# A change to a kernel

A Trainium2 kernel in raw Bass. Each change is traced through the code before it is run; then its result is given, and at the end why.

## The inputs

The reference program's inputs, by name, type and shape:

~~~text
L0_attn_x: float32 [1, 1024, 256]
L0_attn_wq: float32 [256, 256]
L0_attn_wk: float32 [256, 256]
L0_attn_wv: float32 [256, 256]
L0_attn_wo: float32 [256, 256]
L0_ffn_gate_weight: float32 [64, 256]
L0_ffn_w_gate: float32 [64, 256, 96]
L0_ffn_w_up: float32 [64, 256, 96]
L0_ffn_w_down: float32 [64, 96, 256]
~~~

## The kernel

This version passes the check below. Parts that the changes do not touch are left out, as marked.

~~~python
from contextlib import ExitStack
import concourse.bass as bass
from concourse import mybir
F32 = mybir.dt.float32
F32R = mybir.dt.float32r
BF16 = mybir.dt.bfloat16
I32 = mybir.dt.int32
U32 = mybir.dt.uint32
ALU = mybir.AluOpType
ACT = mybir.ActivationFunctionType
AX = mybir.AxisListType
P = 128
N = 1024
D = 256
NT = N // P
DC = D // P
H = 16
DK = D // H
HG = 4
G = H // HG
VW = 32
E = 64
K = 8
I = 96
ROW = D + 1 + 2 * K
TOK, EXP, WGT = D, D + 1, D + 1 + K
W_ROW = DC * 2 * I + D
MASKED = -1.0e30
TAKEN = -3.0e38
EPS = 1e-5
LN_BATCHES = (0, 2, 5, NT)
PAIRS = N * K
U = 8
FIRST = 2
STEPS = -(-(PAIRS // P + E - 1 - FIRST) // U)
MIN_STEPS = -(-(E - FIRST) // U)
TILES = STEPS * U + U
NY = 4
QUARTERS = 4
BOUNDED = "the tables are made with first slots clamped to PAIRS and experts to E - 1"
B_BANKS, PV_BANK, A_BANKS = (0, 1, 2), 3, (5, 6, 7)
HALF = N // 2
CT = NT // 2
AHEAD = HG * 12
FIRST_STEPS = 6
OUT_START = 12
NEG_LAG = 2
STAGE_DMAS = 5
SLOTS = 3
def a_units(i):
    width = (i + 1) * P
    return [(0, width)] if width <= 512 else [(0, 512), (512, width - 512)]
def halves(kt):
    return [(max(kt * P, lo), lo + HALF) for lo in (0, HALF) if kt * P < lo + HALF]
def attention_order():
    stream = []
    for g in range(G):
        tiles = list(reversed(range(NT)))
        if g == 0:
            tiles = tiles[CT:] + tiles[:CT]
        for n, i in enumerate(tiles):
            for j in range(HG):
                stream.append((i + 1, [("max", g, i, j, u) for u in range(len(a_units(i)))]))
                if j == NEG_LAG and n == CT:
                    stream.append((0, [("neg", g, tiles[0] // CT)]))
                if j == NEG_LAG and n == 0 and g > 1:
                    stream.append((0, [("neg", g - 1, 0)]))
        if g in (0, G - 1):
            stream.append((0, [("neg", g, tiles[-1] // CT)]))
    group_work = HG * NT * (NT + 1) // 2
    at, taken = {}, 0
    for g in range(-1, G + 1):
        weight = [step + 1 + (step or (NT if g > 0 else 0)) for step in range(NT)]
        for step in range(NT):
            for j in range(HG):
                here = at[(g, step, j)] = []
                if step == 1 and j == HG - 1 and g >= 1:
                    here += [("post", g - 1, q) for q in range(2)]
                if (g, step, j) == (1, 7, 3):
                    here.append(("table",))
                if g == G - 1 and step * HG + j >= OUT_START:
                    n = step * HG + j - OUT_START
                    here += [("att", n)] if n < NT else []
                    here += [("out", n - 1)] if 1 <= n <= NT else []
                if g < 0:
                    first = HG * CT * (CT + 1) // 2
                    share = first * (j + 1) // HG if step == 0 else \
                        first + (group_work + AHEAD - first) * min(step, FIRST_STEPS) // FIRST_STEPS
                else:
                    share = group_work * (g + 1) + AHEAD + group_work * (
                        sum(weight[:step]) * HG + weight[step] * (j + 1)) // (sum(weight) * HG)
                while stream and (taken < share or stream[0][0] == 0):
                    work, units = stream.pop(0)
                    taken += work
                    here += units
    return at
def wait_turn(eng, semaphore, value):
    if not isinstance(value, int) or value > 0:
        eng.wait_ge(semaphore, value)
def build(nc, x, cos, sin, w_in, w_out, w_gu, w_down, out):
    ctx = ExitStack()
    with ctx:
        def sb(name, shape, dt=F32):
            return ctx.enter_context(nc.sbuf_tensor(name, shape, dt))
        def sem(name):
            return ctx.enter_context(nc.semaphore(name))
        def dram(name, shape, dt=F32):
            return nc.dram_tensor(name, shape, dt).ap()
        WIN = 3 * D + E
        qk_parts = dram("qk_parts", [2 * D, 2, N])
        slots = dram("slots", [PAIRS + P, ROW])
        y_acc = [dram(f"y_acc{j}", [N + P, D]) for j in range(NY)]
        x_sb = sb("x_sb", [P, NT, D])
        rows = sb("rows", [P, NT, ROW])
        w_out_sb = sb("w_out_sb", [P, DC, D])
        ident = sb("ident", [P, P])
        ones = sb("ones", [P, P])
        ident_b = sb("ident_b", [P, P], BF16)
        ones_b = sb("ones_b", [P, P], BF16)
        zero_b = sb("zero_b", [P, P], BF16)
        before_b = sb("before_b", [P, P], BF16)
        mask_kq = sb("mask_kq", [P, P], BF16)
        mask_qk = sb("mask_qk", [P, 512], BF16)
        zero = sb("zero", [P, 3 * D])
        part = sb("part", [P, 2])
        stats = sb("stats", [P, NT, 6])
        moments = sb("moments", [P, NT, 2])
        rstd = sb("rstd", [P, NT])
        var_eps = sb("var_eps", [P, NT])
        minus_half = sb("minus_half", [P, NT])
        v_aug = sb("v_aug", [P, NT, H, VW])
        qz = [sb(f"qz{b}", [P, 2, HG, HALF], F32R) for b in range(SLOTS - 1)]
        kz = [sb(f"kz{b}", [P, 2, HG, HALF], F32R) for b in range(SLOTS - 1)]
        mx = sb("mx", [P, 2, 2, HG, CT])
        mx_low = sb("mx_low", [P, 2, HG, CT])
        neg_hi = sb("neg_hi", [HG * CT, 2, 2, P], F32R)
        neg_lo = sb("neg_lo", [HG * CT, 2, 2, P], F32R)
        probs = sb("probs", [P, 2, HG, N])
        att_raw = sb("att_raw", [P, N])
        rec = sb("rec", [P, 4, HG])
        att = sb("att", [P, NT, D])
        logits = sb("logits", [P, NT, E])
        top_v = sb("top_v", [P, NT, K])
        top_i = sb("top_i", [P, NT, K], U32)
        replaced = sb("replaced", [P, NT, E])
        chosen = sb("chosen", [P, NT, E], BF16)
        top_d = sb("top_d", [P, NT, K])
        top_e = sb("top_e", [P, NT, K])
        top_s = sb("top_s", [P, NT])
        top_r = sb("top_r", [P, NT])
        slot_map = replaced
        slot_f = sb("slot_f", [P, NT, K])
        slot_i = sb("slot_i", [P, NT, K], I32)
        tok_i = sb("tok_i", [P, NT], I32)
        cnt = sb("cnt", [P, E])
        end_e = sb("end_e", [P, E])
        base_e = sb("base_e", [P, E])
        n_i = sb("n_i", [P, 2, E], I32)
        n_e = sb("n_e", [P, E])
        t_end = sb("t_end", [P, E])
        t_beg = sb("t_beg", [P, E])
        shift_e = sb("shift_e", [P, E])
        is_le = sb("is_le", [P, 2, E])
        hot = sb("hot", [P, E])
        junk_e = sb("junk_e", [P, 2, E])
        col = sb("col", [P, 6])
        spread = sb("spread", [P, 3, P])
        tile_e = sb("tile_e", [1, TILES], I32)
        tile_row = sb("tile_row", [1, 2 * TILES], I32)
        tile_exp = sb("tile_exp", [P, TILES])
        tile_out = sb("tile_out", [P, TILES])
        steps_f = sb("steps_f", [P, 1], I32)
        steps_i = sb("steps_i", [P, 1], I32)
        def part_of(flat, n, width, rows_=P):
            return flat[0:rows_, n * width:(n + 1) * width]
        v_flat = v_aug[:, :, :, :].rearrange("p t h c -> p (t h c)")
        probs_flat = probs[:, :, :, :].rearrange("p b h n -> p (b h n)")
        att_flat = att[:, :, :].rearrange("p t d -> p (t d)")
        attT = probs_flat[:, U * W_ROW:U * W_ROW + N]
        attT_first = rows[:, :, :].rearrange("p t r -> p (t r)")[:, 0:N]
        xg = [part_of(v_flat[:, NT * H * VW - U * ROW:NT * H * VW], u, ROW) for u in range(U)]
        w_all = [part_of(probs_flat, u, W_ROW) for u in range(U)]
        wgu = [w[:, 0:DC * 2 * I] for w in w_all]
        wdn = [w[0:I, DC * 2 * I:W_ROW] for w in w_all]
        y_sb = [part_of(att_raw, u, D) for u in range(NY)]
        xgT = [part_of(att_flat, u, D) for u in range(2)]
        th = [part_of(att_flat, 4 + u, P, I) for u in range(2)]
        sg = [part_of(att_flat, 6 + u, P, I) for u in range(2)]
        hidden_sb = sb("hidden_sb", [I, 2 * P])
        hh = [hidden_sb[:, u * P:(u + 1) * P] for u in range(2)]
        w_junk = [sb(f"w_junk{u}", [P, K]) for u in range(NY)]
        w_slot = [sb(f"w_slot{u}", [P, 1]) for u in range(NY)]
        dst = [sb(f"dst{u}", [P, 1], I32) for u in range(NY)]
        front = ExitStack()
        def front_sb(name, shape, dt=F32):
            return front.enter_context(nc.sbuf_tensor(name, shape, dt))
        cos_sb = front_sb("cos_sb", [P, NT, DK])
        sin_sb = front_sb("sin_sb", [P, NT, DK])
        w_in_sb = front_sb("w_in_sb", [P, DC, WIN])
        xnT = front_sb("xnT", [P, DC, N])
        rope_c = front_sb("rope_c", [P, 2, 2 * D])
        rope_s = front_sb("rope_s", [P, 2, 2 * D])
        qk_rot = front_sb("qk_rot", [P, 2, 2 * D])
        part_hi = front_sb("part_hi", [P, 2, 4 * P], F32R)
        part_lo = front_sb("part_lo", [P, 2, 4 * P], F32R)
        front.close()
        qz.append(sb("qz2", [P, 2, HG, HALF], F32R))
        kz.append(sb("kz2", [P, 2, HG, HALF], F32R))
        ps = ctx.enter_context(nc.psum_tensor("ps", [P, 8, 512], F32))
        s_x = [sem(f"x_loaded{t}") for t in range(NT)]
        s_wqk = sem("qk_weights_loaded")
        s_w = sem("weights_loaded")
        s_rope_tab = sem("rope_tables_loaded")
        s_const = sem("constants_ready")
        s_pchain = sem("pool_chain")
        s_vchain = sem("vector_chain")
        s_zero = sem("zeros_ready")
        s_clear = [sem(f"spare_rows_set{b}") for b in range(SLOTS)]
        s_zeroed = sem("scratch_zeroed")
        s_var = sem("variances_ready")
        s_rstd = sem("rstd_ready")
        s_ident = sem("identity_ready")
        s_xn = sem("rows_normalised")
        s_xT = sem("rows_transposed")
        s_xTe = sem("xnT_ready")
# ... lines 226 to 247 left out
        s_op = sem("out_projected")
        s_res = sem("residual_ready")
        s_resd = sem("residual_stored")
        s_chosen = sem("chosen_ready")
        s_d = sem("top_differences")
        s_e = sem("top_exponentials")
        s_route = sem("rows_complete")
        s_cnt = sem("counts_made")
        s_smap = sem("counts_used")
        s_sloti = sem("slot_numbers")
        s_scat = sem("rows_scattered")
        s_spread = sem("tile_columns")
        s_table = sem("tile_tables")
        s_xg = [sem(f"tile_rows{u}") for u in range(U)]
        s_wt = [sem(f"tile_gate_up_loaded{u}") for u in range(U)]
        s_wd = [sem(f"tile_down_loaded{u}") for u in range(U)]
        s_T = sem("tile_transposed")
        s_Te = sem("tile_xT_ready")
        s_gu = sem("tile_gate_up")
        s_th = sem("tile_tanh")
        s_sg = sem("tile_silu")
        s_h = sem("tile_hidden")
        s_dn = sem("tile_down")
        s_meta = sem("tile_destinations")
        s_y = sem("tile_result")
        s_add = [sem(f"tile_added{u}") for u in range(NY)]
        s_yl = [sem(f"results_loaded{k}") for k in range(NY - 1)]
        s_yq = [sem(f"last_results_loaded{q}") for q in range(QUARTERS)]
        s_turn = sem("tile_may_be_added")
        s_fin = sem("buffer_summed")
        s_out = sem("stored")
        CONSTS = 9
        a_at = attention_order()
        a_order = [unit for units in a_at.values() for unit in units]
        a_no = {unit: n for n, unit in enumerate(a_order)}
        neg_order = [unit[1:] for unit in a_order if unit[0] == "neg"]
        def a_bank(unit):
            return ps[:, A_BANKS[a_no[unit] % len(A_BANKS)], :]
        b_order = [(g, kt, j, lo) for g in range(G) for kt in reversed(range(NT)) for j in range(HG)
                   for lo, _ in halves(kt)]
        b_numbers = {unit: n for n, unit in enumerate(b_order)}
        def b_no(g, kt, j, lo=None):
            return b_numbers[(g, kt, j, halves(kt)[-1][0] if lo is None else lo)]
        def head_rows(tile, g, j, tile_no, rows_):
            c, t = divmod(tile_no, CT)
            return tile[g % SLOTS][0:rows_, c, j, t * P:(t + 1) * P]
        def sum_buf(k):
            j = NY - 1 - k
            return probs[:, j // 2, 2 * (j % 2):2 * (j % 2) + 2, :].rearrange("p a (t d) -> p (a t) d", d=D)
        def additions(more, j):
            return more * (16 * U // NY) + 16 * (U // NY + (j < FIRST))
        def quarter(q):
            return slice(q * NT // QUARTERS, (q + 1) * NT // QUARTERS)
        block = ctx.enter_context(nc.Block())
        @block.sync
        def _(sp):
            xv = x.rearrange("(t p) d -> t p d", p=P)
            w_in_rows = w_in.rearrange("(c p) n -> p c n", p=P)
            for t in range(NT):
                sp.dma_start(x_sb[:, t, :], xv[t]).then_inc(s_x[t], 16)
                if t == 1:
                    sp.dma_start(w_in_sb[:, :, 0:2 * D], w_in_rows[:, :, 0:2 * D]).then_inc(s_wqk, 16)
            sp.dma_start(w_in_sb[:, :, 2 * D:WIN], w_in_rows[:, :, 2 * D:WIN]).then_inc(s_w, 16)
            sp.dma_start(w_out_sb[:, :, :], w_out.rearrange("(c p) n -> p c n", p=P)).then_inc(s_w, 16)
            def clear_rows(b):
                sp.wait_ge(s_zero, 2)
                for tile, lo, hi, src in ((qz, 64, P, zero), (kz, 64, 96, zero), (kz, 96, 98, ones), (kz, 98, P, zero)):
                    sp.dma_start(tile[b][lo:hi].bitcast(F32).rearrange("p c h (a n) -> p (c h a) n", n=P),
                                 src[lo:hi, 0:P].rearrange("p (a n) -> p a n", a=1)
                                 .to_broadcast([hi - lo, HG * NT, P])).then_inc(s_clear[b], 16)
            def zero_scratch():
                for j in range(NY):
                    for r in range(0, N + P, 3 * P):
                        sp.dma_start(y_acc[j][r:r + 3 * P, :].rearrange("(p a) d -> p (a d)", a=3),
                                     zero[:, :]).then_inc(s_zeroed, 16)
                sp.dma_start(slots[PAIRS:PAIRS + P, :], zero[:, 0:ROW]).then_inc(s_zeroed, 16)
            def store_parts(t):
                for w, (tile, ready) in enumerate(((part_hi, s_hi), (part_lo, s_lo))):
                    sp.wait_ge(ready, t + 1)
                    sp.dma_start(qk_parts[:, w, :].rearrange("(b p) n -> p b n", p=P)[:, :, t * P:(t + 1) * P],
                                 tile[:, t % 2, :].bitcast(F32).rearrange("p (b n) -> p b n", n=P),
                                 ).then_inc(s_parts[t % 2], 16)
            def stage_k(g, c):
                f, n = D + g * HG * DK, slice(c * HALF, (c + 1) * HALF)
                parts = qk_parts[f:f + HG * DK, :, n]
                for r, step, src in ((0, 1, parts), (32, 2, parts[:, 1:2]), (33, 2, parts[:, 0:1])):
                    sp.dma_start(kz[g % SLOTS][r:r // 32 * 32 + 32:step, c, :, :].bitcast(F32),
                                 src.rearrange("(j f) w n -> (f w) j n", j=HG)).then_inc(s_staged[g % SLOTS][c], 16)
            def stage_q(g, c):
                f, n = g * HG * DK, slice(c * HALF, (c + 1) * HALF)
                for r in (0, 32):
                    sp.dma_start(qz[g % SLOTS][r:r + 2 * DK, c, :, :].bitcast(F32),
                                 qk_parts[f:f + HG * DK, :, n].rearrange("(j f) w n -> (f w) j n", j=HG),
                                 ).then_inc(s_staged[g % SLOTS][c], 16)
            def stage(g, c):
                stage_k(g, c)
                stage_q(g, c)
            def place_negmax(g, c):
                sp.wait_ge(s_neg, neg_order.index((g, c)) + 1)
                sp.wait_ge(s_clear[g % SLOTS], 16 * 4)
                for r, src in ((96, neg_hi), (97, neg_lo)):
                    sp.dma_start(qz[g % SLOTS][r:r + 1, c, :, :].bitcast(F32).rearrange("o h (i q) -> o (h i) q", q=P),
                                 src[:, g % 2, c, :].bitcast(F32)).then_inc(s_negd[g % SLOTS][c], 16)
            sp.wait_ge(s_w, 32)
            clear_rows(0)
            for t in range(NT):
                store_parts(t)
                if t == CT:
                    for b in range(2):
                        sp.wait_ge(s_parts[b], 16 * CT)
                    stage(0, 0)
            for b in range(2):
                sp.wait_ge(s_parts[b], 16 * NT)
            stage(0, 1)
            stage(1, 1)
            stage(1, 0)
            clear_rows(1)
            place_negmax(0, 0)
            sp.wait_ge(s_vlog, NT)
            clear_rows(2)
            stage(2, 1)
            stage(2, 0)
            place_negmax(0, 1)
            zero_scratch()
            for g, c in neg_order[2:]:
                if (g, c) == (2, 1):
                    sp.wait_ge(s_bp, b_no(0, 0, HG - 1) + 1)
                    stage(3, 1)
                    stage(3, 0)
                place_negmax(g, c)
            sp.wait_ge(s_table, 1)
            sp.wait_ge(s_scat, 16 * NT * K)
            more = sp.value_load(steps_i[0:1, 0:1], min_val=MIN_STEPS - 1, max_val=STEPS - 1)
            def numbers(turn):
                _, v = nc.values_load_multi_w_load_instructions(
                    tile_row[0:1, bass.ds(turn * (2 * U), 2 * U)], engines=[mybir.EngineType.SP],
                    min_val=0, max_val=PAIRS, skip_runtime_bounds_check_because=BOUNDED)
                return [(v[2 * u], nc.s_assert_within(v[2 * u + 1], 0, E - 1,
                                                      skip_runtime_bounds_check_because=BOUNDED)) for u in range(U)]
            def load_rows(first, u):
                sp.dma_start(xg[u], slots[bass.ds(first, P), :]).then_inc(s_xg[u], 16)
            def load_weights(expert, u):
                sp.dma_start(wgu[u], w_gu[bass.ds(expert, 1), :, :].rearrange("a p i -> (a p) i")).then_inc(s_wt[u], 16)
            first_tiles = numbers(0)
            done = -(-U * ROW // (H * VW))
            sp.wait_ge(s_pv, (G - 1) * NT + done)
            for u, (first, _) in enumerate(first_tiles):
                load_rows(first, u)
            for u, (_, expert) in enumerate(first_tiles):
                if u == 0:
                    sp.wait_ge(s_pv, G * NT - 1)
                if u == HG * N // W_ROW:
                    sp.wait_ge(s_pv, G * NT)
                load_weights(expert, u)
                sp.dma_start(wdn[u], w_down[bass.ds(expert, 1), :, :].rearrange("a i d -> (a i) d")).then_inc(s_wd[u], 16)
            sp.wait_ge(s_zeroed, 16 * (3 * NY + 1))
            sp.wait_ge(s_res, NT // 2)
            sp.dma_start(y_acc[0][0:N, :].rearrange("(t p) d -> p t d", p=P), x_sb[:, :, :]).then_inc(s_resd, 16)
            with sp.Fori(0, STEPS) as s:
                with sp.If(s <= more):
                    for u, (first, expert) in enumerate(numbers(s + 1)):
                        last = s * U + u
                        sp.wait_ge(s_T, last + 1)
                        sp.wait_ge(s_meta, last + 1)
                        load_rows(first, u)
                        sp.wait_ge(s_gu, last + 1)
                        load_weights(expert, u)
            for u in range(U):
                sp.wait_ge(s_xg[u], more * 16 + 32)
                sp.wait_ge(s_wt[u], more * 16 + 32)
                sp.wait_ge(s_wd[u], more * 16 + 32)
            yv = [y_acc[j][0:N, :].rearrange("(t p) d -> p t d", p=P) for j in range(NY)]
            for k in range(NY):
                j = (FIRST + k) % NY
                sp.wait_ge(s_add[j], additions(more, j))
                if k < NY - 1:
                    sp.dma_start(sum_buf(k), yv[j]).then_inc(s_yl[k], 16)
                if k == 0:
                    sp.wait_ge(s_dn, more * U + U + FIRST)
            for q in range(QUARTERS):
                sp.dma_start(sum_buf(NY - 1)[:, quarter(q), :], yv[j][:, quarter(q), :]).then_inc(s_yq[q], 16)
            for q in range(QUARTERS):
                sp.wait_ge(s_fin, q + 1)
                sp.dma_start(out.rearrange("(t p) d -> p t d", p=P)[:, quarter(q), :],
                             sum_buf(0)[:, quarter(q), :]).then_inc(s_out, 16)
            sp.wait_ge(s_resd, 16)
            sp.wait_ge(s_out, 16 * QUARTERS)
        @block.gpsimd
        def _(pool):
            chained = [0]
            def link(ins):
                chained[0] += 1
                ins.then_inc(s_pchain, 1)
                pool.wait_ge(s_pchain, chained[0])
            link(pool.memset(ident[:, :], 0.0))
            pool.affine_select(out=ident[:, :], in_=ident[:, :], compare_op=ALU.not_equal, fill=1.0, base=0,
                               pattern=[[-1, P]], channel_multiplier=1).then_inc(s_ident, 1)
            pool.memset(zero[:, :], 0.0).then_inc(s_zero, 1)
            pool.memset(ones[:, :], 1.0).then_inc(s_zero, 1)
            link(pool.memset(minus_half[:, :], -0.5))
            for lo, hi in zip(LN_BATCHES, LN_BATCHES[1:]):
                pool.wait_ge(s_var, hi)
                pool.tensor_tensor(rstd[:, lo:hi], var_eps[:, lo:hi], minus_half[:, lo:hi], ALU.pow).then_inc(s_rstd, 1)
            def constants(n):
                if n == 0:
                    link(pool.memset(ident_b[:, :], 0.0))
                    pool.affine_select(out=ident_b[:, :], in_=ident_b[:, :], compare_op=ALU.not_equal, fill=1.0, base=0,
                                       pattern=[[-1, P]], channel_multiplier=1).then_inc(s_const, 1)
                    pool.memset(ones_b[:, :], 1.0).then_inc(s_const, 1)
                    pool.memset(zero_b[:, :], 0.0).then_inc(s_const, 1)
                if n == 1:
                    link(pool.memset(before_b[:, :], 1.0))
                    pool.affine_select(out=before_b[:, :], in_=before_b[:, :], compare_op=ALU.is_gt, fill=0.0, base=0,
                                       pattern=[[1, P]], channel_multiplier=-1).then_inc(s_const, 1)
                if n == 2:
                    link(pool.memset(mask_kq[:, :], 0.0))
                    pool.affine_select(out=mask_kq[:, :], in_=mask_kq[:, :], compare_op=ALU.is_ge, fill=MASKED, base=0,
                                       pattern=[[1, P]], channel_multiplier=-1).then_inc(s_const, 1)
                if n == 3:
                    link(pool.memset(mask_qk[:, :], 0.0))
                    pool.affine_select(out=mask_qk[:, :], in_=mask_qk[:, :], compare_op=ALU.is_ge, fill=MASKED,
                                       base=HALF - P, pattern=[[-1, HALF]], channel_multiplier=1).then_inc(s_const, 1)
                if n == 4:
                    pool.iota(tok_i[:, :], [[P, NT]], base=0, channel_multiplier=1).then_inc(s_const, 1)
                    pool.iota(part[:, :], [[N, 2]], base=0, channel_multiplier=1,
                              allow_small_or_imprecise_dtypes=True).then_inc(s_const, 1)
                if n == 5:
                    link(pool.memset(v_aug[:, :, :, DK:VW], 0.0))
                    pool.memset(v_aug[:, :, :, DK:DK + 1], 1.0).then_inc(s_const, 1)
            for t in range(NT):
                pool.wait_ge(s_rope, 3 * (t + 1))
                if t >= 2:
                    pool.wait_ge(s_qkT, t - 1)
                pool.tensor_tensor(qk_rot[:, t % 2, :], rope_c[:, t % 2, :], rope_s[:, t % 2, :],
                                   ALU.add).then_inc(s_rot, 1)
                constants(t)
            pool.wait_ge(s_route, 1)
            pool.wait_ge(s_sloti, 1)
            for t in range(NT):
                for k in range(K):
                    pool.indirect_dma_start(slots[:, :], bass.IndirectOffsetOnAxis(ap=slot_i[:, t, k:k + 1], axis=0),
                                            rows[:, t, :], None).then_inc(s_scat, 16)
            pool.wait_ge(s_resd, 16)
            pool.wait_ge(s_zeroed, 16 * (3 * NY + 1))
            def add(n, u, before):
                pool.wait_ge(s_y, n + 1)
                wait_turn(pool, s_add[u], 16 * before)
                pool.sem_inc(s_turn, 1)
                pool.indirect_dma_start(y_acc[u][:, :], bass.IndirectOffsetOnAxis(ap=dst[u][:, 0:1], axis=0),
                                        y_sb[u], None, compute_op=ALU.add).then_inc(s_add[u], 16)
            more = pool.value_load(steps_i[0:1, 0:1], min_val=MIN_STEPS - 1, max_val=STEPS - 1)
            def step(s):
                for u in range(FIRST, U + FIRST):
                    add(s * U + u, u % NY, s * (U // NY) + u // NY)
            for n in range(FIRST):
                add(n, n, 0)
            step(0)
            with pool.Fori(1, STEPS) as s:
                with pool.If(s <= more):
                    step(s)
        @block.scalar
        def _(act):
            act.dma_start(cos_sb[:, :, :], cos).then_inc(s_rope_tab, 16)
            act.dma_start(sin_sb[:, :, :], sin).then_inc(s_rope_tab, 16)
            def xT_out(t):
                act.wait_ge(s_xT, t + 1)
                act.activation(xnT[:, :, t * P:(t + 1) * P],
                               ps[:, t % 2, 0:DC * P].rearrange("p (c n) -> p c n", n=P), ACT.Copy).then_inc(s_xTe, 1)
            def v_out(t):
                act.wait_ge(s_projv, t + 1)
                act.activation(v_aug[:, t, :, 0:DK], ps[:, t % 2, 0:D].rearrange("p (h c) -> p h c", c=DK), ACT.Copy)
                act.activation(logits[:, t, :], ps[:, t % 2, D:D + E], ACT.Copy).then_inc(s_vlog, 1)
            def hi_out(t):
                act.wait_ge(s_qkT, t + 1)
                if t >= 2:
                    act.wait_ge(s_parts[t % 2], 32 * (t // 2))
                act.activation(part_hi[:, t % 2, :], ps[:, 6 + t % 2, :], ACT.Copy).then_inc(s_hi, 1)
            xT_out(0)
            for t in range(NT):
                if t + 1 < NT:
                    xT_out(t + 1)
                if t >= 1:
                    hi_out(t - 1)
            v_out(0)
            v_out(1)
            hi_out(NT - 1)
            for t in range(2, NT):
                v_out(t)
            def exps(g, step, j):
                kt = NT - 1 - step
                if step >= 2 or g > 0:
                    act.wait_ge(s_pv, g * NT + step - 1)
                for lo, hi in halves(kt):
                    n = b_no(g, kt, j, lo)
                    act.wait_ge(s_bp, n + 1)
                    act.activation(probs[:, step % 2, j, lo:hi],
                                   ps[:, B_BANKS[n % len(B_BANKS)], lo % HALF:(hi - 1) % HALF + 1],
                                   ACT.Exp, scale=DK ** -0.5).then_inc(s_be, 1)
            def att_out(g):
                act.wait_ge(s_pv, (g + 1) * NT)
                if g >= 1:
                    act.wait_ge(s_ap, a_no[("post", g - 1, 1)] + 1)
                act.activation(att_raw[:, :], ps[:, PV_BANK:PV_BANK + 2, :].rearrange("p a b -> p (a b)"),
                               ACT.Copy).then_inc(s_acc, 1)
            for g in range(G):
                for step in range(NT):
                    for j in range(HG):
                        exps(g, step, j)
                    if g == 0 and step == 0:
                        act.wait_ge(s_d, 1)
                        act.activation(top_e[:, :, :], top_d[:, :, :], ACT.Exp).then_inc(s_e, 1)
                    if g > 0 and step == 0:
                        att_out(g - 1)
            att_out(G - 1)
            act.wait_ge(s_table, 1)
            more = act.value_load(steps_i[0:1, 0:1], min_val=MIN_STEPS - 1, max_val=STEPS - 1)
            def experts(turn):
                return nc.values_load_multi_w_load_instructions(
                    tile_e[0:1, bass.ds(turn * U, U)], engines=[mybir.EngineType.Activation],
                    min_val=0, max_val=E - 1, skip_runtime_bounds_check_because=BOUNDED)[1]
            def load_down(expert, u):
                act.dma_start(wdn[u], w_down[bass.ds(expert, 1), :, :].rearrange("a i d -> (a i) d")).then_inc(s_wd[u], 16)
            for q in range(2):
                act.wait_ge(s_aT, q + 1)
                act.activation(attT[:, q * HALF:(q + 1) * HALF], ps[:, q, :], ACT.Copy).then_inc(s_aTe, 1)
            def tanh(n, b):
                act.wait_ge(s_gu, n + 1)
                wait_turn(act, s_h, n - 1)
                act.activation(th[b], ps[0:I, 2 + b, 0:P], ACT.Tanh, scale=0.5).then_inc(s_th, 1)
            def result(n, u, b, added):
                act.wait_ge(s_dn, n + 1)
                act.wait_ge(s_meta, n + 1)
                wait_turn(act, s_add[u], 16 * added)
                act.activation(y_sb[u], ps[:, 4 + b, 0:D], ACT.Copy, scale=w_slot[u][:, 0:1]).then_inc(s_y, 1)
            def step(s):
                later = experts(s + 1)
                for u in range(FIRST, U + FIRST):
                    n = s * U + u
                    tanh(n, u % 2)
                    result(n - 1, (u - 1) % NY, (u - 1) % 2, s * (U // NY) + (u - 1) // NY)
                    load_down(later[u - FIRST], u - FIRST)
            tanh(0, 0)
            for n in range(1, FIRST):
                tanh(n, n)
                result(n - 1, n - 1, n - 1, 0)
            step(0)
            with act.Fori(1, STEPS) as s:
                with act.If(s <= more):
                    step(s)
            result(more * U + U + FIRST - 1, FIRST - 1, FIRST - 1, more * (U // NY) + U // NY)
        @block.tensor
        def _(pe):
            def x_transpose(t):
                pe.wait_ge(s_xn, t + 1)
                if t >= 2:
                    pe.wait_ge(s_xTe, t - 1)
                for c in range(DC):
                    last = pe.transpose(ps[:, t % 2, c * P:(c + 1) * P], rows[:, t, c * P:(c + 1) * P], ident[:, :])
                last.then_inc(s_xT, 1)
            def project(t):
                pe.wait_ge(s_xTe, t + 1)
                if t >= 2:
                    pe.wait_ge(s_rope, 3 * (t - 1))
                for c in range(DC):
                    last = pe.matmul(ps[:, 2 + t % 2, 0:2 * D], xnT[:, c, t * P:(t + 1) * P],
                                     w_in_sb[:, c, 0:2 * D], start=(c == 0), stop=(c == DC - 1))
                last.then_inc(s_proj, 1)
            def project_v(t):
                if t >= 2:
                    pe.wait_ge(s_vlog, t - 1)
                else:
                    pe.wait_ge(s_xTe, NT)
                for c in range(DC):
                    last = pe.matmul(ps[:, t % 2, 0:WIN - 2 * D], xnT[:, c, t * P:(t + 1) * P],
                                     w_in_sb[:, c, 2 * D:WIN], start=(c == 0), stop=(c == DC - 1))
                last.then_inc(s_projv, 1)
            def qk_transpose(t):
                pe.wait_ge(s_rot, t + 1)
                if t >= 2:
                    pe.wait_ge(s_lo, t - 1)
                for b in range(4):
                    last = pe.transpose(ps[:, 6 + t % 2, b * P:(b + 1) * P], qk_rot[:, t % 2, b * P:(b + 1) * P],
                                        ident[:, :])
                last.then_inc(s_qkT, 1)
            pe.wait_ge(s_ident, 1)
            x_transpose(0)
            pe.wait_ge(s_wqk, 16)
            for t in range(NT):
                if t + 1 < NT:
                    x_transpose(t + 1)
                project(t)
                if t >= 1:
                    qk_transpose(t - 1)
            pe.wait_ge(s_w, 32)
            project_v(0)
            project_v(1)
            qk_transpose(NT - 1)
            pe.wait_ge(s_const, CONSTS)
            pe.wait_ge(s_lo, NT)
            def counts():
                pe.wait_ge(s_chosen, 1)
                for t in range(NT):
                    pe.matmul(ps[:, 3, 0:E], ones_b[:, :], chosen[:, t, :], start=(t == 0), stop=(t == NT - 1))
                for t in range(NT):
                    for s in range(t + 1):
                        last = pe.matmul(ps[:, 4, t * E:(t + 1) * E], before_b[:, :] if s == t else ones_b[:, :],
                                         chosen[:, s, :], start=(s == 0), stop=(s == t))
                last.then_inc(s_cnt, 1)
            def a_free(unit):
                n = a_no[unit]
                if n >= len(A_BANKS):
                    pe.wait_ge(s_ad, n - len(A_BANKS) + 1)
                return a_bank(unit)
            def max_scores(g, i, j, u):
                lo, width = a_units(i)[u]
                if (j, u) == (0, 0):
                    for c in range(1 if g == 0 and i < CT else 2):
                        pe.wait_ge(s_staged[g % SLOTS][c], 16 * STAGE_DMAS * (g // SLOTS + 1))
                    pe.wait_ge(s_clear[g % SLOTS], 16 * 4)
                bank = a_free(("max", g, i, j, u))
                pe.matmul(bank[:, 0:width], head_rows(qz, g, j, i, 96), kz[g % SLOTS][0:96, lo // HALF, j, 0:width],
                          start=True, stop=True).then_inc(s_ap, 1)
            def neg_transpose(g, c):
                bank = a_free(("neg", g, c))
                if c == 1:
                    pe.wait_ge(s_mx, g + 1)
                else:
                    pe.wait_ge(s_ad, a_no[("max", g, 0, HG - 1, 0)] + 1)
                pe.transpose(bank[0:HG * CT, 0:P], mx[:, g % 2, c, :, :].rearrange("p h i -> p (h i)"),
                             ident[:, :]).then_inc(s_ap, 1)
            def scores(g, kt, j):
                for lo, hi in halves(kt):
                    n = b_no(g, kt, j, lo)
                    if n >= len(B_BANKS):
                        pe.wait_ge(s_be, n - len(B_BANKS) + 1)
                    a, b = lo % HALF, (hi - 1) % HALF + 1
                    bank = ps[:, B_BANKS[n % len(B_BANKS)], :]
                    last = pe.matmul(bank[:, a:b], head_rows(kz, g, j, kt, P), qz[g % SLOTS][:, lo // HALF, j, a:b],
# ... lines 686 to 709 left out
            def post(g, q):
                bank = a_free(("post", g, q))
                pe.wait_ge(s_acc, g + 1)
                for t in range(4):
                    last = pe.transpose(bank[:, t * P:(t + 1) * P], att_raw[:, (4 * q + t) * P:(4 * q + t + 1) * P],
                                        ident[:, :])
                last.then_inc(s_ap, 1)
            def spread_columns():
                bank = a_free(("table",))
                pe.wait_ge(s_spread, 1)
                pe.matmul(bank[:, 0:3 * P], ones[:, :], spread[:, :, :].rearrange("p a b -> p (a b)"),
                          start=True, stop=True).then_inc(s_ap, 1)
            def att_transpose(t):
                bank = a_free(("att", t))
                pe.wait_ge(s_att, 4)
                pe.transpose(bank[:, 0:P], att[:, t, 0:P], ident[:, :]).then_inc(s_ap, 1)
            def out_first(t):
                bank = a_free(("out", t))
                pe.wait_ge(s_ad, a_no[("att", t)] + 1)
                pe.matmul(bank[:, 0:D], attT_first[:, t * P:(t + 1) * P], w_out_sb[:, 0, :],
                          start=True, stop=True).then_inc(s_ap, 1)
# ... lines 731 to 771 left out
            def transpose_rows(n, u, b, turn):
                pe.wait_ge(s_xg[u], 16 * turn + 16)
                wait_turn(pe, s_Te, n - 1)
                for c in range(DC):
                    last = pe.transpose(ps[:, b, c * P:(c + 1) * P], xg[u][:, c * P:(c + 1) * P], ident[:, :])
                last.then_inc(s_T, 1)
            def gate_up(n, u, b, turn):
                pe.wait_ge(s_Te, n + 1)
                pe.wait_ge(s_wt[u], 16 * turn + 16)
                wait_turn(pe, s_h, n - 1)
                for w in range(2):
                    for c in range(DC):
                        last = pe.matmul(ps[0:I, 2 + b, w * P:(w + 1) * P], wgu[u][:, (2 * c + w) * I:(2 * c + w + 1) * I],
                                         xgT[b][:, c * P:(c + 1) * P], start=(c == 0), stop=(c == DC - 1))
                last.then_inc(s_gu, 1)
            def down(n, u, b, turn):
                pe.wait_ge(s_h, n + 1)
                pe.wait_ge(s_wd[u], 16 * turn + 16)
                pe.matmul(ps[:, 4 + b, 0:D], hh[b], wdn[u], start=True, stop=True).then_inc(s_dn, 1)
            def step(s):
                for u in range(FIRST, U + FIRST):
                    n = s * U + u
                    gate_up(n, u % U, u % 2, s + u // U)
                    transpose_rows(n + 2, (u + 2) % U, u % 2, s + (u + 2) // U)
                    down(n - 1, (u - 1) % U, (u - 1) % 2, s + (u - 1) // U)
                    wait_turn(pe, s_y, n - 1)
# ... lines 798 to 811 left out
        def _(dve):
            chained = [0]
            def link(ins):
                chained[0] += 1
                ins.then_inc(s_vchain, 1)
                dve.wait_ge(s_vchain, chained[0])
            def measure(t):
                dve.wait_ge(s_x[t], 16)
                link(dve.bn_stats(stats[:, t, :], x_sb[:, t, :]))
                link(dve.bn_aggr(moments[:, t, :], stats[:, t, :]))
                dve.tensor_scalar(var_eps[:, t:t + 1], moments[:, t, 1:2], EPS, None, ALU.add).then_inc(s_var, 1)
            def normalise(t):
                dve.wait_ge(s_rstd, sum(t >= border for border in LN_BATCHES))
                dve.tensor_scalar(rows[:, t, 0:D], x_sb[:, t, :], moments[:, t, 0:1], rstd[:, t:t + 1],
                                  ALU.subtract, ALU.mult).then_inc(s_xn, 1)
            def rotate(t):
# ... lines 828 to 832 left out
                def table(tab):
                    return tab[:, t, :].rearrange("p (a c) -> p a c", a=1).to_broadcast([P, heads, DK])
# ... lines 835 to 839 left out
            def lo_out(t):
                dve.wait_ge(s_hi, t + 1)
                if t >= 2:
                    dve.wait_ge(s_parts[t % 2], 32 * (t // 2))
                dve.tensor_tensor(part_lo[:, t % 2, :], ps[:, 6 + t % 2, :], part_hi[:, t % 2, :].bitcast(F32),
                                  ALU.subtract).then_inc(s_lo, 1)
# ... lines 846 to 860 left out
            def choose():
# ... lines 862 to 870 left out
                dve.tensor_tensor(top_d[:, :, :], top_v[:, :, :], top_v[:, :, 0:1].to_broadcast([P, NT, K]),
                                  ALU.subtract).then_inc(s_d, 1)
                dve.tensor_copy(rows[:, :, EXP:EXP + K], top_i[:, :, :])
                link(dve.tensor_copy(rows[:, :, TOK:TOK + 1], tok_i[:, :].rearrange("p (t a) -> p t a", a=1)))
            def count_and_map():
                dve.wait_ge(s_cnt, 1)
# ... lines 877 to 888 left out
            def weights():
                dve.wait_ge(s_e, 1)
                link(dve.tensor_reduce(top_s[:, :], top_e[:, :, :], AX.X, ALU.add))
                link(dve.reciprocal(top_r[:, :], top_s[:, :]))
                dve.scalar_tensor_tensor(rows[:, :, WGT:WGT + K], top_e[:, :, :], 0.5,
                                         top_r[:, :].rearrange("p (t a) -> p t a", a=1).to_broadcast([P, NT, K]),
                                         ALU.mult, ALU.mult).then_inc(s_route, 1)
            def tile_counts():
                link(dve.tensor_scalar(n_i[:, 0, :], cnt[:, :], float(P - 1), None, ALU.add))
                link(dve.tensor_scalar(n_i[:, 1, :], n_i[:, 0, :], P.bit_length() - 1, None, ALU.arith_shift_right))
                link(dve.tensor_scalar(n_e[:, :], n_i[:, 1, :], 1.0, None, ALU.max))
                link(dve.tensor_tensor_scan(t_end[:, :], ones[:, 0:E], n_e[:, :], 0.0, ALU.mult, ALU.add))
            def tile_ranges():
                dve.tensor_scalar(steps_f[:, :], t_end[:, E - 1:E], float(-FIRST - 1), None, ALU.add)
                link(dve.tensor_tensor(t_beg[:, :], t_end[:, :], n_e[:, :], ALU.subtract))
                dve.tensor_scalar(steps_i[:, :], steps_f[:, :], U.bit_length() - 1, None, ALU.arith_shift_right)
                dve.scalar_tensor_tensor(shift_e[:, :], t_beg[:, :], -float(P), base_e[:, :], ALU.mult, ALU.add)
                dve.tensor_scalar(is_le[:, 0, :], t_beg[:, :], part[:, 0:1], None, ALU.is_le)
                link(dve.tensor_scalar(is_le[:, 1, :], t_end[:, :], part[:, 0:1], None, ALU.is_le))
            def tile_experts():
                dve.tensor_reduce(col[:, 0:1], is_le[:, 1, :], AX.X, ALU.add)
                link(dve.tensor_tensor(hot[:, :], is_le[:, 0, :], is_le[:, 1, :], ALU.subtract))
                dve.tensor_tensor_reduce(junk_e[:, 0, :], hot[:, :], shift_e[:, :], 1.0, 0.0, ALU.mult, ALU.add,
                                         col[:, 1:2])
                link(dve.tensor_tensor_reduce(junk_e[:, 1, :], hot[:, :], end_e[:, :], 1.0, 0.0, ALU.mult, ALU.add,
                                              col[:, 2:3]))
            def tile_columns():
                dve.tensor_scalar(col[:, 3:4], col[:, 0:1], float(E - 1), None, ALU.min)
                link(dve.scalar_tensor_tensor(col[:, 4:5], part[:, 0:1], float(P), col[:, 1:2], ALU.mult, ALU.add))
                link(dve.tensor_scalar(col[:, 4:5], col[:, 4:5], float(PAIRS), None, ALU.min))
                link(dve.tensor_tensor(col[:, 5:6], col[:, 2:3], col[:, 4:5], ALU.subtract))
                for a, c in enumerate((4, 3, 5)):
                    last = dve.tensor_scalar(spread[:, a, :], ident[:, :], col[:, c:c + 1], None, ALU.mult)
                last.then_inc(s_spread, 1)
# ... lines 923 to 952 left out
            def use_neg(g, c):
                unit = ("neg", g, c)
                dve.wait_ge(s_ap, a_no[unit] + 1)
                bank = a_bank(unit)[0:HG * CT, 0:P]
                link(dve.tensor_scalar(neg_hi[:, g % 2, c, :], bank, -1.0, None, ALU.mult))
                dve.scalar_tensor_tensor(neg_lo[:, g % 2, c, :], bank, -1.0, neg_hi[:, g % 2, c, :].bitcast(F32),
                                         ALU.mult, ALU.subtract).then_inc(s_neg, 1)
                dve.wait_ge(s_neg, neg_order.index((g, c)) + 1)
                dve.sem_inc(s_ad, 1)
            def use_post(g, q):
                unit = ("post", g, q)
                dve.wait_ge(s_ap, a_no[unit] + 1)
                bank = a_bank(unit).rearrange("p (t h c) -> p t h c", h=HG, c=VW)
                link(dve.reciprocal(rec[:, :, :].rearrange("p t (h a) -> p t h a", a=1), bank[:, :, :, DK:DK + 1]))
                dve.tensor_tensor(
                    att[:, 4 * q:4 * q + 4, g * HG * DK:(g + 1) * HG * DK].rearrange("p t (h c) -> p t h c", c=DK),
                    bank[:, :, :, 0:DK],
                    rec[:, :, :].rearrange("p t (h a) -> p t h a", a=1).to_broadcast([P, 4, HG, DK]),
                    ALU.mult).then_inc(s_att, 1)
                dve.wait_ge(s_att, 2 * g + q + 1)
                dve.sem_inc(s_ad, 1)
            def use_att(t):
                unit = ("att", t)
                if t == 0:
                    dve.wait_ge(s_scat, 16 * NT * K)
                dve.wait_ge(s_ap, a_no[unit] + 1)
                dve.tensor_copy(attT_first[:, t * P:(t + 1) * P], a_bank(unit)[:, 0:P]).then_inc(s_ad, 1)
            def use_out(t):
                unit = ("out", t)
                dve.wait_ge(s_ap, a_no[unit] + 1)
                dve.tensor_tensor(x_sb[:, t, :], a_bank(unit)[:, 0:D], x_sb[:, t, :], ALU.add).then_inc(s_ad, 1)
# ... lines 984 to 1005 left out
            def meta(n, u, y, turn, added):
                dve.wait_ge(s_xg[u], 16 * turn + 16)
                wait_turn(dve, s_add[y], 16 * added)
                dve.scalar_tensor_tensor(w_junk[y][:, :], xg[u][:, EXP:EXP + K], tile_exp[:, bass.ds(n, 1)],
                                         xg[u][:, WGT:WGT + K], ALU.is_equal, ALU.mult, accum_out=w_slot[y][:, 0:1])
                dve.tensor_tensor(dst[y][:, 0:1], xg[u][:, TOK:TOK + 1], tile_out[:, bass.ds(n, 1)],
                                  ALU.max).then_inc(s_meta, 1)
            def rows_out(n, b):
                dve.wait_ge(s_T, n + 1)
                wait_turn(dve, s_gu, n - 1)
                dve.tensor_copy(xgT[b], ps[:, b, 0:DC * P]).then_inc(s_Te, 1)
            def hidden(n, b):
                dve.wait_ge(s_th, n + 1)
                dve.scalar_tensor_tensor(sg[b], th[b], 1.0, ps[0:I, 2 + b, 0:P],
                                         ALU.add, ALU.mult).then_inc(s_sg, 1)
                dve.wait_ge(s_sg, n + 1)
                wait_turn(dve, s_dn, n - 1)
                dve.tensor_tensor(hh[b], sg[b], ps[0:I, 2 + b, P:2 * P], ALU.mult).then_inc(s_h, 1)
            def step(s):
                for u in range(FIRST, U + FIRST):
                    n = s * U + u
                    rows_out(n + 2, u % 2)
                    hidden(n, u % 2)
                    meta(n, u % U, u % NY, s + u // U, s * (U // NY) + u // NY)
# ... lines 1030 to 1047 left out
def kernel(**inputs):
# ... lines 1049 to 1055 left out
    sin = np.repeat(np.sin(ang), 2, axis=1).astype(f32) * np.tile(np.array([-1, 1], f32), DK // 2)
    def by_tile(a):
        return np.ascontiguousarray(a.reshape(NT, P, DK).transpose(1, 0, 2))
# ... lines 1059 to 1068 left out
    args = [nc.dram_tensor(k, v.shape, mybir.dt.from_np(v.dtype), kind="ExternalInput").ap() for k, v in arrays.items()]
    out = nc.dram_tensor("out", (N, D), F32, kind="ExternalOutput").ap()
# ... lines 1071 to 1074 left out
~~~

## The check

Each version is built for the chip and then run in the instruction-level simulator with its race detector on. The run must end, and the outputs must be finite and agree with the reference within bounds. A version can fail by a data race, a semaphore race, a deadlock, NaN or inf, wrong values, a read of memory that it has not written, or a refusal by the build. The simulator fills memory that was never written with NaN and refuses most reads of bytes that still belong to an earlier tile. The race detector takes semaphore waits and drains, with what follows from them, as order. Queue order serves between TensorE's matmuls and transposes, except in the row-tile case below; on another engine it does not order a compute instruction's write after an earlier compute instruction's read, whatever the distance. It also counts as data races, when nothing orders them, two engines on one PSUM bank and 32-partition quadrant, reads included; two matmuls from different row tiles of one tiling mode into one bank and quadrant; and two Pool instructions in which different Q7 cores both read or both write the same 16 partitions, the cores being counted from each operand's start partition. A wait on an engine's compute instruction covers its earlier compute instructions. Most reads of SBUF or PSUM bytes last written under another tensor's name are refused, padding included.

## Change 1, to the kernel above

~~~diff
--- before.py
+++ after.py
@@ -22,7 +22,7 @@
 E = 64
 K = 8
 I = 96
-ROW = D + 1 + 2 * K
+ROW = 320
 TOK, EXP, WGT = D, D + 1, D + 1 + K
 W_ROW = DC * 2 * I + D
 MASKED = -1.0e30
@@ -445,6 +445,7 @@
             pool.memset(zero[:, :], 0.0).then_inc(s_zero, 1)
             pool.memset(ones[:, :], 1.0).then_inc(s_zero, 1)
             link(pool.memset(minus_half[:, :], -0.5))
+            pool.memset(rows[:, :, WGT + K:ROW], 0.0).then_inc(s_zero, 1)
             for lo, hi in zip(LN_BATCHES, LN_BATCHES[1:]):
                 pool.wait_ge(s_var, hi)
                 pool.tensor_tensor(rstd[:, lo:hi], var_eps[:, lo:hi], minus_half[:, lo:hi], ALU.pow).then_inc(s_rstd, 1)
@@ -482,6 +483,7 @@
                                    ALU.add).then_inc(s_rot, 1)
                 constants(t)
             pool.wait_ge(s_route, 1)
+            pool.wait_ge(s_zero, 3)
             pool.wait_ge(s_sloti, 1)
             for t in range(NT):
                 for k in range(K):
~~~

### Trace

1. The hunks.
   - `ROW` goes from 256+1+16 = 273 to 320. It sizes `rows`, the DRAM tensor `slots`, the views `xg[u]`, the wait constant `done`, the source `zero[:, 0:ROW]`, and the row pitch under `attT_first`.
   - Pool gains `memset(rows[:, :, WGT + K:ROW], 0.0)`, columns 273 to 319 of 8 tiles, with a third increment of `s_zero`.
   - Pool gains `wait_ge(s_zero, 3)` before the scatters.

2. SBUF space, because `rows` grows by 8·47·4 = 1504 bytes.
   - `x_sb` 8192, `rows` 10240, `w_out_sb` 2048, `ident` and `ones` 1024, bf16 constants 2304, `zero` 3072, `part` to `minus_half` 360: 27240.
   - `v_aug` 16384, two `qz` and two `kz` 65536, `mx` and `mx_low` 384, `neg_hi` and `neg_lo` 4096, `probs` 32768: 146408.
   - `att_raw` 4096, `rec` 64, `att` 8192, then `logits` to `tok_i` 6752: 165512.
   - `cnt` to `spread` 5144: 170656. Tables with TILES = 16·8+8 = 136 take 2720, the steps 8, `hidden_sb` 1024, `w_junk`, `w_slot` and `dst` 160: 174568.
   - The front tensors take 1024+6656+8192+5·4096 = 36352, more than the 32768 of `qz2` and `kz2`.
   - The peak is 210920. The Trainium skill's SBUF page gives 224−16, or about 208 KiB. That leaves about 1,900; rounding the tiny tensors to 32 bytes costs about 312 more. It fits. The shift of 1504 = 47·32 keeps 32-byte alignment, and the front-to-`qz2` overlay keeps its relative offsets.

3. Do the `xg` views stay inside `v_aug` and off live V data? `v_flat` has 8·16·32 = 4096 columns. U·ROW = 2560, so `xg[0]` starts at 1536, `xg[4]` at 2816, and `xg[7]` ends at 4096. One V tile has 512 columns, so the views cover tiles 3 to 7 exactly. `done = -(-U * ROW // (H * VW))` = 2560/512 = 5. In group G−1 the first five steps use kt = 7, 6, 5, 4, 3 by `kt = NT - 1 - step`. `sp.wait_ge(s_pv, (G - 1) * NT + done)` waits for 24+5 = 29, after which tiles 3 to 7 are read. Tile 2 ends at column 1536. The boundary touches without overlapping.

4. Can a wait on `s_zero` be met by the wrong increments? `clear_rows` waits for 2, meaning `zero` and `ones`. Could the third memset supply one of the two? Before it stands `link(pool.memset(minus_half[:, :], -0.5))`, which makes Pool wait on `s_pchain`; that wait covers the earlier `zero` and `ones` memsets. The third increment therefore always comes after the first two. The new wait for 3 needs all three, and all precede it on Pool, so nothing hangs.

5. Does the strided memset touch bytes another engine uses? Columns 273 to 319 are disjoint from 0:D, TOK 256, EXP 257:265 and WGT 265:273. `normalise` also waits on `s_rstd`, raised by a Pool instruction after the memset, so even its writes are ordered. The memset is an SBUF write from partition 0 over 128 partitions; each Q7 core fills its own 16. Its neighbour, the `pow`, reads `var_eps` and the already completed `minus_half`.

6. Who writes every byte of `rows[:, t, :]` before the scatter? `normalise` writes 0:256, `choose` prints the writes of TOK and EXP, and `weights` writes WGT before `s_route`. The padding comes from the memset. Issue order alone would not order a Pool DMA behind Pool's memset; `pool.wait_ge(s_zero, 3)` does. Without the memset the 47 columns would be NaN; they are zero.

7. The later overwrite: `attT_first` is flat columns 0:1024, now tiles 0 to 2 and 64 columns of tile 3, padding included. It is the same tensor name. `use_att(0)` waits for `s_scat` at 16·64 = 1024, so all 64 scatters have read the rows, and they follow the memset through the wait.

8. DRAM side. `slots` is [8320, 320]. The scatter source and destination rows both have 320 elements. `zero[:, 0:ROW]` takes 320 of 768 columns, filling the spare rows. `load_rows` moves [128, 320] into a 320-wide view; first rows are at most 8192, so the end is 8320, in bounds. The DMA counts stay 12+1 for `s_zeroed` and 64 for `s_scat`.

9. Later reads. PE transposes `xg[u]` columns 0:256; `meta` reads TOK, EXP and WGT at fixed offsets. No printed consumer computes on the padding. The hidden parts of `choose`, `tables` and `kernel` are not judged.

10. Weighing. No fault was found. The riskiest access is the load into `xg[0]` at column 1536, closed by `sp.wait_ge(s_pv, (G - 1) * NT + done)` with `done` = 5; next is the scatter's read of the padding, closed by `pool.wait_ge(s_zero, 3)`. The remaining doubt is the SBUF margin of under 2 KiB. The forecast is a pass.

Verdict before the run: it passes the check (chance of passing: 91 in 100).

### Result

The version passed the check. It also gave the right result on a Trainium2 chip.

## Why change 1 passed

A near version read memory that it had not written, or went out of bounds:

~~~text
RuntimeError: Attempt to read data for sbuf tensor rows (id: 7) accessed memory that's partially uninitialized
~~~

From that version to this one:

~~~diff
--- before.py
+++ after.py
@@ -446,4 +446,5 @@
             pool.memset(ones[:, :], 1.0).then_inc(s_zero, 1)
             link(pool.memset(minus_half[:, :], -0.5))
+            pool.memset(rows[:, :, WGT + K:ROW], 0.0).then_inc(s_zero, 1)
             for lo, hi in zip(LN_BATCHES, LN_BATCHES[1:]):
                 pool.wait_ge(s_var, hi)
@@ -483,4 +484,5 @@
                 constants(t)
             pool.wait_ge(s_route, 1)
+            pool.wait_ge(s_zero, 3)
             pool.wait_ge(s_sloti, 1)
             for t in range(NT):
~~~

The likeliest place to break is the padding that `ROW = 320` creates. Before, `ROW` was 273 and every column had a writer: `normalise` 0:256, `TOK` 256, `EXP` 257:265, `WGT` 265:273. Now columns 273 to 319 of `rows` have none before the scatters except `pool.memset(rows[:, :, WGT + K:ROW], 0.0)`, and each scatter sends the whole `rows[:, t, :]`.

The near version lacks that memset. Its message names tensor `rows` as partially uninitialized. The reader is likely the `indirect_dma_start` into `slots`, though the message does not name the instruction. The deciding rule comes from the check and the message: most reads of never-written SBUF bytes are refused.

`pool.wait_ge(s_zero, 3)` states that the memset's completion, not its place in the queue, precedes the scatters. It is not the only such order: `link(pool.memset(ident_b[:, :], 0.0))` in `constants(0)` makes Pool wait for a later Pool instruction, and that wait covers the memset. The near version lacks both lines, so the memset without the wait is not run.

The other width-dependent places hold by count. The eight `xg` views take 2560 columns from 1536, exactly V tiles 3 to 7, and `done` stays 5 (2184 columns before also rounded up to 5 tiles), so the load waits for `s_pv` at 29. SBUF sums to 210920 of about 212,800 bytes, or 211232 with small tensors rounded to 32.

The trace in hindsight. The forecast was right. Step 6 decided it: it lists the writer of every column and says that without the memset the 47 columns would be NaN. The near version's run agrees. Steps 6 and 10 credit the order of memset and scatter to `pool.wait_ge(s_zero, 3)` alone and miss that the `s_pchain` waits in `constants` already give it. The recount confirms the space sum, the 1504 bytes of growth, the 312 bytes of rounding, and `s_scat` at 1024.

Step 10 put the load into `xg[0]` first and the padding read second; the near version failed on the padding. The result settles the doubt about the SBUF margin. For the `EXP` and `TOK` writes step 6 rests on printed lines of `choose`. Step 9 leaves the hidden parts of `choose`, `tables` and `kernel` unjudged.

To carry over. When a row is widened past its fields and a DMA moves the whole row, find a writer for each padding column and a completion wait between that writer and the DMA. Also recount the views and wait constants derived from the width.
